# A change to a kernel

A Trainium2 kernel in raw Bass. Each change is traced through the code before it is run; then its result is given, and at the end why.

## The inputs

From the reference program:

~~~python
kernel_name = 'mk_adaln_attn_ffn_d2_seqx_r4_903e4a'
~~~

The reference program's inputs, by name, type and shape:

~~~text
x: float32 [8, 512, 256]
cond_1024: float32 [8, 256]
L0_cond_weight: float32 [1, 256, 256, 1]
L0_attn_adj_rows: int32 [32768]
L0_attn_adj_cols: int32 [32768]
L0_attn_adj_vals: float32 [32768]
L0_attn_wq: float32 [256, 64]
L0_attn_wk: float32 [256, 64]
L0_attn_wv_w: float32 [256, 256]
L0_attn_wv_b: float32 [256]
L0_attn_qkv_w: float32 [256, 1536]
L0_attn_out_w: float32 [512, 256]
L0_attn_out_b: float32 [256]
L0_attn_conv_w: float32 [8, 1, 33, 1]
L0_cond2_Wx: float32 [256, 1024]
L0_cond2_Wh: float32 [256, 1024]
L0_cond2_b: float32 [1024]
L0_ffn_Wq: float32 [256, 1024]
L0_ffn_bq: float32 [1024]
L0_ffn_Wk: float32 [256, 1024]
L0_ffn_bk: float32 [1024]
L0_ffn_Wv: float32 [256, 1024]
L0_ffn_bv: float32 [1024]
L0_ffn_Wr: float32 [256, 16]
L0_ffn_br: float32 [16]
L0_ffn_Wo: float32 [256, 256]
L0_ffn_bo: float32 [256]
L1_cond_base_up: float32 [256, 256]
L1_cond_base_down: float32 [256, 256]
L1_cond_ln_gamma: float32 [256]
L1_cond_ln_beta: float32 [256]
L1_cond_W1: float32 [256, 256]
L1_cond_bias1: float32 [256]
L1_cond_W2: float32 [256, 8192]
L1_cond_bias2: float32 [8192]
L1_attn_norm_weight: float32 [256]
L1_attn_w_qkv: float32 [3072, 256]
L1_attn_w_out: float32 [256, 1024]
L1_attn_persist_mem: float32 [16, 4, 64]
L1_cond2_Wx: float32 [256, 256]
L1_cond2_Wh: float32 [256, 256]
L1_cond2_b: float32 [256]
L1_ffn_gate_w: float32 [256, 16]
L1_ffn_gate_b: float32 [16]
L1_ffn_shared_wg: float32 [256, 128]
L1_ffn_shared_wu: float32 [256, 128]
L1_ffn_shared_wd: float32 [128, 256]
L1_ffn_experts_wg: float32 [16, 256, 128]
L1_ffn_experts_wu: float32 [16, 256, 128]
L1_ffn_experts_wd: float32 [16, 128, 256]
~~~

## The kernel

This version passes the check below. Parts that the changes do not touch are left out, as marked.

~~~python
import concourse.bass as bass
from concourse import mybir
from contextlib import ExitStack, contextmanager
import numpy as np
P=128
F32=mybir.dt.float32; F16=mybir.dt.float16; BF16=mybir.dt.bfloat16; U32=mybir.dt.uint32
ALU = mybir.AluOpType
ACT = mybir.ActivationFunctionType
X_AX=mybir.AxisListType.X
NB,T,D,NH=8,512,256,256
C=16
I=128; NE=16; NX=NE+1
HEADS,DH,PM=16,64,4
# ... lines 14 to 19 left out
LH,LMK,TAPS,PINV=8,64,33,6
LI=LH*DH; LP=LH//2; GROUP=T//LMK; EDGES=32768; ECH=EDGES//P; EGRP=4; WIN=P+TAPS-1
# ... lines 22 to 36 left out
def make_ident(nc, ident):
    with ExitStack() as ctx:
        s=ctx.enter_context(semaphores(nc,"ident_"))("step")
        with nc.Block() as blk:
            @blk.gpsimd
            def _(pool):
                nc.gpsimd.memset(ident[:,:],0.0).then_inc(s,1)
                pool.wait_ge(s,1)
                nc.gpsimd.affine_select(out=ident[:,:],in_=ident[:,:],compare_op=ALU.not_equal,fill=1.0,base=0,pattern=[[-1,P]],channel_multiplier=1).then_inc(s,1)
                pool.wait_ge(s,2)
def dense_stage(nc, XT, HT, x, xT, condT, wT_in, h0T, lm, loads):
    with ExitStack() as ctx:
        sb=lambda n,s,d=F32: ctx.enter_context(nc.sbuf_tensor("mod_"+n,s,d))
        sem=ctx.enter_context(semaphores(nc,"mod_"))
        XB=4; WB=3
        W=sb("W",[P,2,D]); xn=sb("xn",[P,XB,2,2*D]); wy=sb("wy",[P,WB,2,D]); sq=sb("sq",[P,2,2,D]); rt=sb("rt",[P,2,D]); dn=sb("dn",[P,2,D]); eps=sb("eps",[P,1]); ones=sb("ones",[P,P]); ysc=sb("ysc",[P,2,NB])
        ps_n=ctx.enter_context(nc.psum_tensor("mod_ps_n",[P,2,512],F32)); ps_d=ctx.enter_context(nc.psum_tensor("mod_ps_d",[P,2,2,512],F32))
        x_in=[sem(f"x_in{i}") for i in range(XB)]; w_in,h_in,xt_in,rest_in,const,yscaled,modded,squared,summed,rooted,inverted,mixed,kept,meaned=[sem(n) for n in "w_in,h_in,xt_in,rest_in,const,yscaled,modded,squared,summed,rooted,inverted,mixed,kept,meaned".split(",")]
        block=ctx.enter_context(nc.Block())
        @block.sync
        def _(sp):
# ... lines 58 to 63 left out
            for dst,src in loads: sp.dma_start(dst,src).then_inc(rest_in,16)
# ... lines 65 to 90 left out
        def _(act):
            act.wait_ge(const,2); act.wait_ge(yscaled,1); act.wait_ge(w_in,16)
            def modulate(b):
                if b>=WB: act.wait_ge(mixed,b-WB+1)
                for k in range(2): nc.scalar.activation(wy[:,b%WB,k],W[:,k],ACT.Copy,scale=ysc[:,k,b:b+1]).then_inc(modded,1)
# ... lines 96 to 121 left out
def nystrom_stage(nc, HT, lm, wqkv, out_w, out_b, conv, xg, ident, taps_dram):
    with ExitStack() as ctx:
        sb=lambda n,s,d=F32: ctx.enter_context(nc.sbuf_tensor("lm_"+n,s,d))
        v=sb("v",[P,4,LI]); A1T=sb("A1T",[P,LP,T]); A3T=sb("A3T",[P,4,LP,P]); A2b=sb("A2b",[P,LP,P]); i3=sb("i3",[P,LP]); rs=sb("rs",[P,1]); bd=sb("bd",[P,P]); taps=sb("taps",[P,LH,WIN])
        with ExitStack() as c1:
            sb1=lambda n,s,d=F32: c1.enter_context(nc.sbuf_tensor("land_"+n,s,d))
            sem1=c1.enter_context(semaphores(nc,"land_"))
            qbd=sb1("qbd",[P,LP,NB,P]); kl=sb1("kl",[P,LP,NB*LMK]); klbd=sb1("klbd",[P,LP,P])
            qT=sb1("qT",[P,LP,T]); kT=sb1("kT",[P,LP,T]); A1=sb1("A1",[P,4,LI]); A2=sb1("A2",[P,LP,NB*LMK]); A3=sb1("A3",[P,LP,T])
            mx=sb1("mx",[P,3,LP,8]); s1=sb1("s1",[P,2,LP,8]); cm=sb1("cm",[P,LP+2]); m2=sb1("m2",[1,8]); line=sb1("line",[LH,P-1+WIN]); one=sb1("one",[1,P])
            A=c1.enter_context(nc.psum_tensor("land_A",[P,4,512],F32)); B=c1.enter_context(nc.psum_tensor("land_B",[P,4,512],F32))
            const,dv,ac,st,conv_in,line_out,taps_in,zeroed=[sem1(n) for n in "const,dv,ac,st,conv_in,line_out,taps_in,zeroed".split(",")]
            block=c1.enter_context(nc.Block())
            @block.gpsimd
            def _(pool):
# ... lines 137 to 140 left out
                nc.gpsimd.memset(bd[:,:],0.0).then_inc(const,1)
                nc.gpsimd.memset(A2b[:,:,:],0.0).then_inc(const,1)
                pool.wait_ge(const,5)
                for h in range(2): nc.gpsimd.memset(bd[h*DH:(h+1)*DH,h*DH:(h+1)*DH],1.0).then_inc(const,1)
            @block.sync
            def _(sp):
# ... lines 147 to 149 left out
                sp.dma_start(taps_dram,line[:,:].rearrange("h (a l) -> h a l",a=1).broadcast_to([LH,P,P-1+WIN])).then_inc(line_out,16)
# ... lines 151 to 155 left out
            def _(dve):
                c_=[0]
                def step(i):
                    c_[0]+=1; i.then_inc(dv,1); dve.wait_ge(dv,c_[0])
# ... lines 160 to 165 left out
                def soft(ps,dst,w,done):
                    r=lambda a: a.rearrange("p j (b m) -> p j b m",m=LMK)
                    for j in range(LP): i=nc.vector.tensor_reduce(out=mx[:,w,j],in_=ps[:,j].rearrange("p (b m) -> p b m",m=LMK),axis=X_AX,op=ALU.max)
                    step(i)
                    for j in range(LP): i=nc.vector.tensor_tensor(dst[:,j].rearrange("p (b m) -> p b m",m=LMK),ps[:,j].rearrange("p (b m) -> p b m",m=LMK),mx[:,w,j:j+1].rearrange("p a b -> p b a").broadcast_to([P,8,LMK]),ALU.subtract)
                    step(i)
                    dve.wait_ge(ac,done)
                    for j in range(LP): i=nc.vector.tensor_reduce(out=s1[:,w,j],in_=dst[:,j].rearrange("p (b m) -> p b m",m=LMK),axis=X_AX,op=ALU.add)
                    step(i)
                    step(nc.vector.reciprocal(s1[:,w],s1[:,w]))
                    for j in range(LP): i=nc.vector.tensor_tensor(dst[:,j].rearrange("p (b m) -> p b m",m=LMK),dst[:,j].rearrange("p (b m) -> p b m",m=LMK),s1[:,w,j:j+1].rearrange("p a b -> p b a").broadcast_to([P,8,LMK]),ALU.mult)
# ... lines 177 to 184 left out
                dve.wait_ge(ac,6)
                step(nc.vector.reciprocal(i3[:,:],mx[:,2,:,2]))
# ... lines 187 to 192 left out
                step(nc.vector.tensor_copy(A3T[:,:,:,:],B[:,:,:].rearrange("p t (j m) -> p t j m",j=LP)))
# ... lines 194 to 197 left out
                for h in range(2): i=nc.vector.tensor_copy(A2b[h*DH:(h+1)*DH,:,h*DH:(h+1)*DH],A2[h*DH:(h+1)*DH,:,0:LMK])
                step(i)
                dve.wait_ge(st,13)
                step(nc.vector.tensor_copy(rs[:,:],A[:,1,0:1]))
            @block.scalar
            def _(act):
                act.wait_ge(const,5); act.wait_ge(st,1)
                for h in range(2):
                    for j in range(LP):
                        i=nc.scalar.activation(qbd[h*DH:(h+1)*DH,j,:,h*DH:(h+1)*DH],A[h*DH:(h+1)*DH,j].rearrange("p (b m) -> p b m",m=LMK),ACT.Copy,scale=DH**-0.5/GROUP)
                i.then_inc(ac,1)
                act.wait_ge(st,3)
                nc.scalar.activation(qT[:,:,:],A[:,:,:],ACT.Copy,scale=DH**-0.5).then_inc(ac,1)
                act.wait_ge(st,5)
                nc.scalar.activation(v[:,:,:],A[:,:,:],ACT.Copy).then_inc(ac,1)
                act.wait_ge(dv,4)
                nc.scalar.activation(A2[:,:,:],A2[:,:,:],ACT.Exp).then_inc(ac,1)
                act.wait_ge(dv,9)
                nc.scalar.activation(A1[:,:,:],A1[:,:,:],ACT.Exp).then_inc(ac,1)
                act.wait_ge(dv,14)
                for j in range(LP): i=nc.scalar.activation(A3[:,j],B[:,j],ACT.Exp,bias=mx[:,2,j,1:2],accum_out=mx[:,2,j,2:3])
                i.then_inc(ac,1)
                act.wait_ge(st,10)
                nc.scalar.activation(A1T[:,:,:],A[:,:,:],ACT.Copy).then_inc(ac,1)
            @block.tensor
            def _(pe):
                def proj(ps,part,src):
                    for j in range(LP):
                        for k in range(2): i=nc.tensor.matmul(ps[:,j,:],wqkv[:,k,part*LI+j*P:part*LI+(j+1)*P],src[k],start=(k==0),stop=(k==1))
# ... lines 227 to 230 left out
                pe.wait_ge(ac,1); proj(A,0,tok)
                pe.wait_ge(dv,1); proj(B,1,tok)
                pe.wait_ge(ac,2)
                for t in range(4):
                    for k in range(2): i=nc.tensor.matmul(A[:,t,:],HT[:,k,0,t*P:(t+1)*P],wqkv[:,k,2*LI:3*LI],start=(k==0),stop=(k==1))
                i.then_inc(st,1)
                pe.wait_ge(dv,2)
                for j in range(LP):
                    for b in range(NB): i=nc.tensor.matmul(B[:,j,b*LMK:(b+1)*LMK],qbd[:,j,b],kl[:,j,b*LMK:(b+1)*LMK],start=True,stop=True)
                i.then_inc(st,1)
                pe.wait_ge(ac,3)
                for t in range(4):
                    for j in range(LP): i=nc.tensor.matmul(A[:,t,j*P:(j+1)*P],qT[:,j,t*P:(t+1)*P],klbd[:,j],start=True,stop=True)
                i.then_inc(st,1)
                pe.wait_ge(dv,4)
                for j in range(LP): i=nc.tensor.matmul(B[:,j,:],qbd[:,j,0],kT[:,j],start=True,stop=True)
                i.then_inc(st,1)
                pe.wait_ge(dv,13); pe.wait_ge(ac,6); pe.wait_ge(const,7)
                for j in range(LP): i=nc.tensor.matmul(B[:,j,:],bd[:,:],A2[:,j],start=True,stop=True)
                i.then_inc(st,1)
                for j in range(LP):
                    for t in range(4): i=nc.tensor.transpose(A[:,j,t*P:(t+1)*P],A1[:,t,j*P:(j+1)*P],ident[:,:])
                i.then_inc(st,1)
                pe.wait_ge(dv,16)
                for t in range(4):
                    for j in range(LP): i=nc.tensor.transpose(B[:,t,j*P:(j+1)*P],A3[:,j,t*P:(t+1)*P],ident[:,:])
                i.then_inc(st,1)
                pe.wait_ge(dv,17); pe.wait_ge(ac,7)
                for q in range(2): i=nc.tensor.transpose(A[0:1,0,q*P:(q+1)*P],cm[:,q:q+1],ident[:,:])
                i.then_inc(st,1)
                pe.wait_ge(dv,21)
                nc.tensor.matmul(A[:,1,0:1],one[:,:],m2[:,3:4],start=True,stop=True).then_inc(st,1)
        with ExitStack() as c2:
            sb2=lambda n,s,d=F32: c2.enter_context(nc.sbuf_tensor("pinv_"+n,s,d))
# ... lines 265 to 344 stand in the diff
        sb=lambda n,s,d=F32: ctx.enter_context(nc.sbuf_tensor("adj_"+n,s,d))
        sem=ctx.enter_context(semaphores(nc,"adj_"))
        ones=sb("ones",[P,P]); alpha=sb("alpha",[P,T]); wv=sb("wv",[P,2,D]); bv=sb("bv",[P,2])
        EB=4; en=sb("en",[P,EB,2,T]); enced=sem("enced")
        def at_b(X,b): return X[:,:,b,:]
        with ExitStack() as c1:
            sb1=lambda n,s,d=F32: c1.enter_context(nc.sbuf_tensor("edge_"+n,s,d))
            sem1=c1.enter_context(semaphores(nc,"edge_"))
            wq=sb1("wq",[P,2,2*DH]); wk=sb1("wk",[P,2,DH]); enc=sb1("enc",[P,2,T]); q2=sb1("q2",[P,T]); k16=sb1("k16",[P,4,2,DH],F16)
            ri=sb1("ri",[P,ECH],I32); rf=sb1("rf",[P,ECH]); va=sb1("va",[P,ECH]); ci=sb1("ci",[NGRP,CPG],I32); cf=sb1("cf",[NGRP,CPG],F16)
            io_i=sb1("io_i",[P,T],I32); iot=sb1("iot",[P,T],F16); pc_i=sb1("pc_i",[P,4],I32); pc=sb1("pc",[P,4])
            cb=sb1("cb",[P,2,PRE*CPG],F16); CT=sb1("CT",[P,PRE,4,CPG],F16); R=sb1("R",[P,PRE,EGRP,T],F16)
            NA=2; ND=EGRP-NA
            dist=sb1("dist",[P,NA,T],F16); kv=sb1("kv",[P,2,EGRP,DH]); kvp=sb1("kvp",[P,2,EGRP,2,DH],F16); zl=sb1("zl",[P,P],F16); zr=sb1("zr",[P,T],F16)
            pr=sb1("pr",[P,T]); st=sb1("st",[P,4])
            ps_q=c1.enter_context(nc.psum_tensor("edge_q",[P,512],F32)); ps_k=c1.enter_context(nc.psum_tensor("edge_k",[P,512],F32)); ps_g=c1.enter_context(nc.psum_tensor("edge_g",[P,2,512],F32)); ps_s=c1.enter_context(nc.psum_tensor("edge_s",[P,512],F32)); ps_a=c1.enter_context(nc.psum_tensor("edge_a",[P,512],F32))
            w_in,cols_i,rows_i,cols_out,const,enc_made,proj,khi,prep,matched,gathered,weighed,high,low,placed,total,products,spread,maxed,exped,alphad,dvp=[sem1(n) for n in "w_in,cols_i,rows_i,cols_out,const,enc_made,proj,khi,prep,matched,gathered,weighed,high,low,placed,total,products,spread,maxed,exped,alphad,dvp".split(",")]
            onehot=sem1("onehot"); act_onehot=sem1("act_onehot"); apart=sem1("apart"); spread_in=[sem1(f"spread_in{i}") for i in range(2)]; pool_passed=sem1("pool_passed"); pe_passed=sem1("pe_passed")
            NL=NGRP//PRE
            block=c1.enter_context(nc.Block())
            @block.sync
            def _(sp):
                c1.enter_context(nc.allow_non_contiguous_dma(reason="a few small vectors"))
                sp.dma_start(ci[:,:],cols_in.rearrange("(g e) -> g e",e=CPG)).then_inc(cols_i,16)
                for h in range(2): sp.dma_start(wq[:,:,h*DH:(h+1)*DH],wq_w.rearrange("(k p) n -> p k n",p=P)).then_inc(w_in,16)
                sp.dma_start(wk[:,:,:],wk_w.rearrange("(k p) n -> p k n",p=P)).then_inc(w_in,16)
                sp.dma_start(ri[:,:],rows_in).then_inc(rows_i,16)
                sp.dma_start(va[:,:],vals_in).then_inc(rows_i,16)
                sp.dma_start(wv[:,:,:],wv_w.rearrange("(k p) n -> p k n",p=P)).then_inc(w_in,16)
# ... lines 374 to 378 left out
                for l in range(NL):
                    if l>1: sp.wait_ge(matched,(l-1)*PRE)
                    sp.dma_start(cb[:,l%2],src[l:l+1,:].broadcast_to([P,PRE*CPG])).then_inc(spread_in[l%2],16)
            @block.gpsimd
            def _(pool):
# ... lines 384 to 388 left out
                for k in range(2): i=nc.gpsimd.tensor_tensor(enc[:,k],HT[:,k,0,:],xg[:,k],ALU.add)
                i.then_inc(enc_made,1)
                for q in range(EB): nc.gpsimd.tensor_tensor(en[:,q],at_b(HT,q),xg[:,:,:],ALU.add).then_inc(enced,1)
# ... lines 392 to 395 left out
            def _(dve):
                c_=[0]
                def step(i):
                    c_[0]+=1; i.then_inc(dvp,1); dve.wait_ge(dvp,c_[0])
# ... lines 400 to 416 left out
                def weigh_keys(n):
                    u=n%2
                    dve.wait_ge(gathered,n+1)
                    nc.vector.tensor_tensor(kv[:,u],ps_g[:,u,0:EGRP*DH].rearrange("p (c d) -> p c d",d=DH),va[:,n*EGRP:(n+1)*EGRP].rearrange("p (c a) -> p c a",a=1).broadcast_to([P,EGRP,DH]),ALU.mult).then_inc(weighed,1)
# ... lines 421 to 435 left out
            def _(act):
                act.wait_ge(proj,2)
                nc.scalar.activation(q2[:,:],ps_q[:,:],ACT.Copy)
                nc.scalar.activation(k16[:,:,0],ps_k[:,0:4*DH].rearrange("p (t d) -> p t d",t=4),ACT.Copy).then_inc(khi,1)
                act.wait_ge(dvp,1)
                def match(n):
                    if n: act.wait_ge(act_onehot,n)
                    for c in range(NA): i=nc.scalar.activation(dist[:,c],iot[:,:],ACT.Abs,scale=-1.0,bias=rf[:,n*EGRP+ND+c:n*EGRP+ND+c+1])
# ... lines 444 to 446 left out
                    nc.scalar.activation(R[:,n%PRE,ND:EGRP],dist[:,:,:],ACT.Relu,scale=-1.0,bias=1.0).then_inc(act_onehot,1)
                match(0)
                for n in range(NGRP):
                    if n+1<NGRP: match(n+1)
                    act.wait_ge(weighed,n+1)
                    nc.scalar.activation(kvp[:,n%2,:,0],kv[:,n%2],ACT.Copy).then_inc(high,1)
                act.wait_ge(maxed,2)
                nc.scalar.activation(alpha[:,:],ps_a[:,:],ACT.Exp,scale=DH**-0.5,bias=st[:,1:2],accum_out=st[:,2:3]).then_inc(exped,1)
# ... lines 455 to 484 left out
        value,xled,sigd,squared,diffed,moved,mixed,doubled=[sem(n) for n in "value,xled,sigd,squared,diffed,moved,mixed,doubled".split(",")]
# ... lines 486 to 519 left out
        def _(act):
            nc.scalar.activation(sg[:,0,0,0:1],bv[:,0:1],ACT.Sigmoid).then_inc(sigd,1)
            for b in range(NB):
# ... lines 523 to 525 left out
                nc.scalar.activation(sg[:,b%2],xl[:,b%2],ACT.Sigmoid,scale=-1.0).then_inc(sigd,1)
# ... lines 527 to 529 left out
        def _(pool):
            for b in range(NB):
                pool.wait_ge(moved,b+1)
                nc.gpsimd.tensor_tensor(df[:,b%3],df[:,b%3],en[:,b%EB],ALU.add).then_inc(mixed,1)
                if b+EB<NB:
                    pool.wait_ge(mixed,b+1)
                    nc.gpsimd.tensor_tensor(en[:,b%EB],at_b(HT,b+EB),xg[:,:,:],ALU.add).then_inc(enced,1)
def lstm_stage(nc, XT, HT, wx, wh, bias, h0T, g, W2, ident, T=T):
    with ExitStack() as ctx:
# ... lines 539 to 552 left out
        x_staged=sem("x_staged"); x_hi=sem("x_hi"); cell_cleared=sem("cell_cleared"); zeroed=sem("zeroed"); zeros=sb("zeros",[P,C,NB]); x_fp32=sem("x_fp32"); xf=sb("xf",[P,2,C,NB]); split=sem("split"); hi_ready=sem("hi_ready"); wsplit=sem("wsplit"); h0split=sem("h0split"); x_projected=sem("x_projected")
# ... lines 554 to 566 left out
        def gate_bank(st,bank): return banks[:,st,bank,0:(4 if bank==0 else 2)*C*NB].rearrange("p (n s b) -> p n s b",s=C,b=NB)
        def column(bank,n): return ((0,128,768,896),(256,384),(512,640))[bank][n]
# ... lines 569 to 600 left out
        def _(pe):
            def project(st,half,bank,n):
                col=column(bank,n); steps=slice(half*HALF,(half+1)*HALF); out=gate_bank(st,bank)[:,n,steps]
                nc.tensor.matmul(out, bp[:,col:col+128], ones[:,:], start=(half==0 and n==0),stop=False,skip_group_check=True)
# ... lines 605 to 617 left out
            for half in range(2):
                for tile in TILES: last=project(0,half,*tile)
# ... lines 620 to 623 left out
            def recur(st,cs,tiles,hi):
                for k in range(2):
                    for bank,n in tiles:
                        col=column(bank,n); out=gate_bank(st,bank)[:,n,cs]
# ... lines 628 to 652 left out
        def _(act):
            nc.scalar.activation(wxp[:,0],wx[:,:,:],ACT.Copy).then_inc(w_hi,1)
            nc.scalar.activation(whp[:,0],wh[:,:,:],ACT.Copy).then_inc(w_hi,1)
            nc.scalar.activation(tc[:,:,:],h0T[:,:,:],ACT.Sigmoid)
            act.wait_ge(cell_cleared,2)
            with loop(nc,act,NIT) as it:
                for s in range(2*C):
                    st,cs=divmod(s,C)
                    act.wait_ge(ig_ready, it*2*C+s+1)
                    nc.scalar.activation(ig[:,:,:].rearrange("p g (u b) -> p (g u) b",u=2), gate_bank(st,0)[:,:,cs], ACT.Tanh, scale=0.5).then_inc(ig_tanh,1)
# ... lines 663 to 667 left out
                    nc.scalar.activation(tc[:,:,:].rearrange("p u b -> p (u b)"), cell, ACT.Tanh, scale=0.5).then_inc(tanh_ready,1)
        @block.vector
        def _(dve):
# ... lines 671 to 686 left out
            with loop(nc,dve,NIT) as it:
                for s in range(2*C):
# ... lines 689 to 697 left out
                    nc.vector.tensor_tensor(hist[:,:,s],og[:,:,:],tc[:,:,:],ALU.mult).then_inc(split,1)
                    dve.wait_ge(split,it*2*C+s+1)
                    nc.vector.tensor_tensor(hp[:,:,1],hist[:,:,s],hp[:,:,0],ALU.subtract).then_inc(h_ready,1)
            dve.wait_ge(generated,NIT+1)
            for q in range(4):
                for k in range(2):
                    at=(q*2+k)*BR
                    nc.vector.tensor_tensor(wT[:,q,k,:].rearrange("p (b r) -> p b r",r=RANK),ps_w[:,at:at+BR].rearrange("p (r b) -> p b r",b=NB),b2[:,q,k:k+1,:].broadcast_to([P,NB,RANK]),ALU.add).then_inc(biased,1)
# ... lines 706 to 708 left out
def attention_core(nc, XT, HT, c_):
    NP_,BPI,PM,rope=c_.pairs,c_.batch_per_turn,c_.pm,c_.rope
    W_=NP_*P
    S=NP_*BPI
# ... lines 713 to 731 left out
    with ExitStack() as ctx:
        sb=lambda n,s,d=F32: ctx.enter_context(nc.sbuf_tensor(c_.name+"_"+n,s,d))
        sem=ctx.enter_context(semaphores(nc,c_.name+"_"))
# ... lines 735 to 737 left out
        QK=sb("QK",[P,4,2,2,PM+T],F16)
# ... lines 739 to 747 left out
        h_hi,h_ready,cleared,proj,evac,turned,summed,hi,lo,pm_kept=[sem(n) for n in "h_hi,h_ready,cleared,proj,evac,turned,summed,hi,lo,pm_kept".split(",")]
        v_done,v_hi,v_low,o_low=[sem(n) for n in "v_done,v_hi,v_low,o_low".split(",")]
        tail_in=[sem(f"tail_in{i}") for i in range(4)] if rope else None
        s_done,maxed,m_step,m_ready,m_turned,m_copied=[sem(n) for n in "s_done,maxed,m_step,m_ready,m_turned,m_copied".split(",")]
        st_done,exped,p_low,pv_done,inverted,o_ready,o_turned,o_kept=[sem(n) for n in "st_done,exped,p_low,pv_done,inverted,o_ready,o_turned,o_kept".split(",")]
# ... lines 753 to 762 left out
        def _(pe):
            pe.wait_ge(cleared,6)
            def project(it,j):
                n,what=divmod(j,2); m=n%NP_
                pe.wait_ge(evac,it*2*S+j)
                if what==0:
                    pe.wait_ge(added[0],batches_out(it,n-2))
                    if m==0:
                        pe.wait_ge(h_ready,2*(it*BPI+n//NP_)+2)
                        if not rope: pe.wait_ge(c_.w_ready,it*BPI+n//NP_+1)
# ... lines 773 to 847 left out
            def outputs(it,n,m,pairs):
# ... lines 849 to 856 left out
                if pairs[-1]==NP_-1: last.then_inc(o_done[m],1)
# ... lines 858 to 902 left out
        def _(dve):
# ... lines 904 to 911 left out
            def rotate(it,j):
# ... lines 913 to 918 left out
                else:
                    if j>1: dve.wait_ge(lo,it*2*S+j-1)
                    dve.wait_ge(proj,it*2*S+j+1)
                    nc.vector.tensor_scalar(rot_of(j),pj[:,:],c_.bias(batch(it,n),what,n%NP_),c_.gate(batch(it,n),n%NP_),ALU.add,ALU.mult).then_inc(evac,1)
# ... lines 923 to 952 left out
            def normalise(it,n):
# ... lines 954 to 958 left out
                nc.vector.tensor_tensor(o32[:,:,:,:].rearrange("p a h d -> p h a d"),sums[:,:,:,0:DH],inv[:,:,:].rearrange("p h (a o) -> p h a o",o=1).broadcast_to([P,2,QT,DH]),ALU.mult).then_inc(o_ready,1)
# ... lines 960 to 962 left out
            def add_outputs(it,n,m):
# ... lines 964 to 966 left out
                else: nc.vector.scalar_tensor_tensor(out=sliced(XT,m,b),in0=src[:,:],scalar=c_.bo[:,m:m+1],in1=sliced(XT,m,b),op0=ALU.add,op1=ALU.add).then_inc(added[m],1)
# ... lines 968 to 1010 left out
        def _(act):
            act.wait_ge(cleared,6)
            def high(it,j):
                n,what=divmod(j,2)
                if what and rope: nc.scalar.activation(QK[:,n%4,1,:,0:PM],c_.pmk[:,n%NP_],ACT.Copy).then_inc(pm_kept,1)
                act.wait_ge(summed if rope else evac,it*2*S+j+1)
                dst=QK[:,n%4,1,0,PM:PM+T] if what else QK[:,n%4,0,0,0:T]
                nc.scalar.activation(dst,rot_of(j),ACT.Copy).then_inc(hi,1)
            def keep_max(it,n):
                act.wait_ge(m_turned,it*S+n+1)
                nc.scalar.activation(mT[:,:],mtp[:,0:T],ACT.Copy).then_inc(m_copied,1)
# ... lines 1022 to 1033 left out
            def high_values(it,n):
                act.wait_ge(v_done,it*S+n+1)
                nc.scalar.activation(V[:,n%4,0:QT,0,:,0:DH],vo[:,:].rearrange("p (t h d) -> p t h d",t=QT,h=2),ACT.Copy).then_inc(v_hi,1)
            def keep_outputs(it,n):
                act.wait_ge(o_turned,it*S+n+1)
                if rope: nc.scalar.activation(ao[:,n%NP_,0,:],vo[:,:],ACT.Copy).then_inc(o_kept,1)
                else: nc.scalar.activation(ao[:,n%NP_,:],vo[:,:],ACT.Identity,scale=c_.gate(batch(it,n),n%NP_),bias=c_.gated_bias(batch(it,n),n%NP_)).then_inc(o_kept,1)
            def high_tokens(it,n):
                if n>=NP_*HB: act.wait_ge(v_done,it*S+(n//NP_-HB+1)*NP_)
                for k in range(2):
                    nc.scalar.activation(h_of(n)[:,0,k,PM:PM+T],sliced(HT,k,batch(it,n)),ACT.Copy).then_inc(h_hi,1)
# ... lines 1045 to 1072 left out
        def _(pool):
            def turn(it,j):
                pool.wait_ge(evac,it*2*S+j+1)
                nc.gpsimd.tensor_tensor(ab[:,1],ab[:,1],c_.tab[:,1],ALU.mult).then_inc(turned,1)
            def sum_up(it,j):
                if j: pool.wait_ge(lo,it*2*S+j)
                pool.wait_ge(turned,it*2*S+j+1)
                nc.gpsimd.tensor_tensor(rot_of(j),ab[:,0],ab[:,1],ALU.add).then_inc(summed,1)
            def low(it,j):
                n,what=divmod(j,2)
                pool.wait_ge(hi,it*2*S+j+1)
                dst=QK[:,n%4,what,:,PM:PM+T] if what else QK[:,n%4,0,:,0:T]
                nc.gpsimd.tensor_tensor(dst[:,1],rot_of(j),dst[:,0],ALU.subtract).then_inc(lo,1)
# ... lines 1086 to 1106 left out
def attention_stage(nc, XT, HT, w_qkvT, w_outT, pmT, pmV, rope, ident, tails):
    with ExitStack() as ctx:
# ... lines 1109 to 1113 left out
        after=sb("after",[P,P],BF16); ones=sb("ones",[P,P],BF16); identb=sb("identb",[P,P],BF16); identh=sb("identh",[PMR,P],F16)
        with ExitStack() as c1:
# ... lines 1116 to 1119 left out
            ps=c1.enter_context(nc.psum_tensor("attw_ps",[TR,2,512],F32))
            sem1=c1.enter_context(semaphores(nc,"attw_"))
            ld=[sem1(f"chunk_loaded{i}") for i in range(NCH)]; wo_in=sem1("wo_loaded"); tab_in=sem1("table_loaded"); ldk=sem1("memory_keys_loaded"); hi=sem1("hi"); lo=sem1("lo"); g=sem1("masks"); pmh=sem1("pmh"); wo_hi=sem1("wo_hi")
            last_tokens=sem1("last_tokens"); projected=sem1("projected"); kept_hi=sem1("kept_hi"); kept_lo=sem1("kept_lo"); written=sem1("written")
# ... lines 1124 to 1140 left out
            def _(pe):
                pe.wait_ge(last_tokens,3)
                for j in range(2):
# ... lines 1144 to 1148 left out
                    m.then_inc(projected,1)
            @block.scalar
            def _(act):
                for i,c in enumerate(ORDER):
                    act.wait_ge(ld[c],16)
                    nc.scalar.activation(w[:,0,:,c*512:(c+1)*512],st[:,c],ACT.Copy).then_inc(hi,1)
                    if i in (2,3):
                        act.wait_ge(projected,i-1)
                        nc.scalar.activation(kept[:,0,(i-2)*512:(i-1)*512],ps[:,i-2],ACT.Copy).then_inc(kept_hi,1)
                act.wait_ge(wo_in,16)
                nc.scalar.activation(wo[:,0],wo32[:,:,:],ACT.Copy).then_inc(wo_hi,1)
            @block.vector
            def _(dve):
# ... lines 1162 to 1167 left out
                nc.vector.tensor_copy(identb[:,:],ident[:,:]).then_inc(pmh,1)
                nc.vector.memset(pmv[:,:,:],0.0).then_inc(pmh,1)
                for i,c in enumerate(ORDER):
                    dve.wait_ge(hi,i+1)
                    nc.vector.tensor_tensor(w[:,1,:,c*512:(c+1)*512],st[:,c],w[:,0,:,c*512:(c+1)*512],ALU.subtract).then_inc(lo,1)
                    if i in (2,3):
                        dve.wait_ge(kept_hi,i-1)
                        at=slice((i-2)*512,(i-1)*512)
                        nc.vector.tensor_tensor(kept[:,1,at],ps[:,i-2],kept[:,0,at],ALU.subtract).then_inc(kept_lo,1)
# ... lines 1177 to 1189 left out
                def step(i):
                    n[0]+=1; i.then_inc(g,1); pool.wait_ge(g,n[0])
# ... lines 1192 to 1208 left out
def ffn0_stage(nc, XT, HT, Wq,bq,Wk,bk,Wv,bv,Wr,br,Wo,bo, ident, g_dram, i_dram):
    with ExitStack() as ctx:
# ... lines 1211 to 1215 left out
        with ExitStack() as c1:
# ... lines 1217 to 1220 left out
            ld,ldb,ids,mean,lgd,dv,ex,den,wr_out,picked,bl,e0s,all_biases,spread=[sem(n) for n in "ld,ldb,ids,mean,lgd,dv,ex,den,wr_out,picked,bl,e0s,all_biases,spread".split(",")]
            block=c1.enter_context(nc.Block())
            @block.sync
            def _(sp):
# ... lines 1225 to 1231 left out
                sp.wait_ge(dv,8)
                sp.dma_start(i_dram,ti[:,0:K0].bitcast(I32)).then_inc(wr_out,16)
                sp.wait_ge(dv,12)
# ... lines 1235 to 1237 left out
                for h in range(2):
                    sp.dma_start(gate[h*DH:(h+1)*DH,:,:],g_dram.rearrange("b (n h) -> h b n",h=2)[h:h+1].broadcast_to([DH,NB,NP0])).then_inc(bl,16)
                sp.dma_start(idb[:,:],i_dram.rearrange("(a b) k -> a (b k)",a=1).broadcast_to([P,NB*K0])).then_inc(spread,16)
# ... lines 1241 to 1253 left out
            def _(act):
                act.wait_ge(dv,4)
                nc.scalar.activation(dist[:,:],lg[:,:],ACT.Exp,bias=sc[:,0:1],accum_out=sc[:,1:2]).then_inc(ex,1)
                act.wait_ge(dv,9)
# ... lines 1258 to 1260 left out
            def _(dve):
                n=[0]
                def step(i):
                    n[0]+=1; i.then_inc(dv,1); dve.wait_ge(dv,n[0])
# ... lines 1265 to 1314 left out
        def high_weights(act,b,n):
            act.wait_ge(w_loaded,(b+1)*16*3*K0)
            nc.scalar.activation(c.w_of(n)[:,0],wst[:,:,:],ACT.Copy).then_inc(w_hi,1)
# ... lines 1318 to 1322 left out
def cond1_stage(nc, XT, HT, g):
    BR=NB*RANK
    with ExitStack() as ctx:
# ... lines 1326 to 1328 left out
        XB=3
# ... lines 1330 to 1332 left out
        w_hi,w_lo,x_hi,x_first,x_lo,u_done,u_hi,u_lo,mid_done,mid_hi,gelled,mid_lo,v_done,v_hi,v_lo,o_done,added,squared,summed,rooted,inverted,scaled=[sem(n) for n in "w_hi,w_lo,x_hi,x_first,x_lo,u_done,u_hi,u_lo,mid_done,mid_hi,gelled,mid_lo,v_done,v_hi,v_lo,o_done,added,squared,summed,rooted,inverted,scaled".split(",")]
# ... lines 1334 to 1392 left out
        def _(dve):
# ... lines 1394 to 1413 left out
            def normalise(b):
                dve.wait_ge(rooted,b+1)
                if b: dve.wait_ge(scaled,b)
                nc.vector.reciprocal(rr[:,:],rs[:,:]).then_inc(inverted,1)
# ... lines 1418 to 1438 left out
        def _(act):
            def high_x(b):
                if b>=XB: act.wait_ge(mid_done,b-XB+1)
                nc.scalar.activation(xh[:,b%XB,0],XT[:,:,b,:],ACT.Copy).then_inc(x_hi,1)
            nc.scalar.activation(wT16[:,0],wT[:,1:3],ACT.Copy).then_inc(w_hi,1)
            high_x(0)
            nc.scalar.activation(down16[:,0],down[:,:,:],ACT.Copy).then_inc(w_hi,1)
            nc.scalar.activation(wR16[:,0],wR[:,:,:],ACT.Copy).then_inc(w_hi,1)
            high_x(1)
            nc.scalar.activation(up16[:,0],up[:,:,:],ACT.Copy).then_inc(w_hi,1)
            for s in range(SLOTS):
# ... lines 1450 to 1453 left out
                if s>=3:
                    act.wait_ge(summed,s-2)
                    if s>=4: act.wait_ge(inverted,s-3)
                    nc.scalar.activation(rs[:,:],ps_n[:,:],ACT.Sqrt,scale=1.0/D,bias=eps[:,0:1]).then_inc(rooted,1)
# ... lines 1458 to 1474 left out
def rnn_dispatch_stage(nc, XT, HT, Wx, Wh, bias, h0T, gate_w, gate_b, swg, swu, swd, ewg, ewu, ewd, ident, wall, tile_row, last_row, group_experts, pad, pad_row, rows_dram):
    with ExitStack() as ctx:
# ... lines 1477 to 1481 left out
        ps=lambda n: ctx.enter_context(nc.psum_tensor("rnn_"+n,[P,512],F32))
# ... lines 1483 to 1501 left out
        up_done=sem("up_done"); up_sig=sem("up_sig"); product=sem("product"); hid_hi=sem("hid_hi"); hid_lo=sem("hid_lo"); acc_done=sem("acc_done"); kept=sem("kept")
        tagged=[sem(f"tagged{c}") for c in range(2)]; sent=[sem(f"sent{c}") for c in range(2)]; dv=sem("dv"); first_rows=sem("first_rows"); dve_passed=sem("dve_passed"); pool_passed=sem("pool_passed")
# ... lines 1504 to 1527 left out
        def _(pool):
# ... lines 1529 to 1535 left out
            def stage(st,half,done):
                n=0
                for par in range(2):
                    for k in range(2):
                        src=XT[:,k,:,:].rearrange("p b (s q) -> p q s b",q=2)[:,par]
                        n+=1
                        nc.gpsimd.tensor_copy(xf[:,k,par], src[:,bass.ds(half,C//2),:]).then_inc(x_fp32,1)
# ... lines 1543 to 1600 left out
        def _(pe):
# ... lines 1602 to 1642 left out
            def step(half,cs,st,first=False):
                par=cs%2; j=cs//2
                for hpart,ready,wparts in ((0,hi_ready,(0,1)),(1,h_ready,(0,))):
                    if not (first and cs==0): pe.wait_ge(ready, half*C+cs)
                    for k in range(2):
                        for u in range(2):
                            for wpart in wparts:
                                last=nc.tensor.matmul(pre(st,par)[:,u,j], whp[:,wpart,k,u*P:u*P+P], hp[:,k,hpart], start=False,stop=True,skip_group_check=True)
                last.then_inc(pre_ready,1)
            def project_next(half,cs,st):
                if cs<14:
                    if cs==0: pe.wait_ge(x_staged, half*4+8)
# ... lines 1655 to 1665 left out
            with loop(nc,pe,NL) as it:
                for q in range(2):
                    half,st=it*2+q+1,1-q
# ... lines 1669 to 1679 left out
        def _(act):
            def high_weights(buf,x,q):
                dst=wall[:,0,x,q*D:(q+1)*D] if isinstance(x,int) else wall[:,0,bass.ds(x,1),q*D:(q+1)*D].rearrange("p a n -> p (a n)")
                nc.scalar.activation(dst,wst[:,buf,q*D:(q+1)*D],ACT.Copy).then_inc(w_hi,1)
            def tile_work(cs,tile,sp):
                if cs==0:
                    act.wait_ge(h_fp32,tile*C+C)
                    nc.scalar.activation(hs[:,0],hist[:,:,sp].rearrange("p k b s -> p k (b s)"),ACT.Copy).then_inc(hs_hi,1)
# ... lines 1688 to 1690 left out
                if cs==4:
                    act.wait_ge(row_turned,tile+1)
                    act.wait_ge(sent[1],16*tile+16)
                    nc.scalar.activation(xrow[:,sp,:].bitcast(F16)[:,0:D],pr[:,0:D],ACT.Copy).then_inc(row_hi,1)
# ... lines 1695 to 1697 left out
                if cs==11:
                    act.wait_ge(product,tile+1)
                    nc.scalar.activation(hid[:,0],tg[:,:],ACT.Copy).then_inc(hid_hi,1)
                if cs==15:
                    act.wait_ge(acc_done,tile+1)
                    to=base[:,tile] if isinstance(tile,int) else base[:,bass.ds(tile,1)].rearrange("p a d -> p (a d)")
                    nc.scalar.activation(to,pa,ACT.Copy).then_inc(kept,1)
            def step(half,cs,st):
                par=cs%2; j=cs//2
                act.wait_ge(pre_ready, half*C+cs+1)
                nc.scalar.activation(hp[:,:,0], pre(st,par)[:,:,j], ACT.Tanh).then_inc(hi_ready,1)
                nc.scalar.activation(hist[:,:,st,:,cs], pre(st,par)[:,:,j], ACT.Tanh).then_inc(h_fp32,1)
# ... lines 1710 to 1719 left out
            with loop(nc,act,NL) as it:
                for q in range(2):
                    half,st,tile=it*2+q+1,1-q,it*2+q
# ... lines 1723 to 1733 left out
        def _(dve):
# ... lines 1735 to 1737 left out
            def done(i): n[0]+=1; i.then_inc(dv,1)
            def after(): dve.wait_ge(dv,at[0]+n[0])
            def low_weights(buf,x,q,count):
                dve.wait_ge(w_hi,count)
                dst=[wall[:,part,x,q*D:(q+1)*D] if isinstance(x,int) else wall[:,part,bass.ds(x,1),q*D:(q+1)*D].rearrange("p a n -> p (a n)") for part in range(2)]
                nc.vector.tensor_tensor(dst[1],wst[:,buf,q*D:(q+1)*D],dst[0],ALU.subtract).then_inc(w_lo,1)
# ... lines 1744 to 1799 left out
            def step(half,cs,st):
                dve.wait_ge(h_fp32, half*C+cs+1)
                nc.vector.tensor_tensor(hp[:,:,1], hist[:,:,st,:,cs], hp[:,:,0], ALU.subtract).then_inc(h_ready,1)
# ... lines 1803 to 1837 left out
            with loop(nc,dve,NL) as it:
                for q in range(2):
                    half,st,tile=it*2+q+1,1-q,it*2+q
# ... lines 1841 to 1873 left out
def expert_stage(nc, XT, HT, ident, wall, tile_row, last_row, group_experts, pad, pad_row, rows_dram, found_dram, out):
# ... lines 1875 to 1877 left out
    with ExitStack() as c2:
        sb2=lambda n,s,d=F32: c2.enter_context(nc.sbuf_tensor("exp_"+n,s,d))
        sem2=c2.enter_context(semaphores(nc,"exp_"))
        G=4; NG=MAXT//G; NF=FULL//G; NC=NT//G; XB=6; YB=4
        ps=lambda n,s,d=F32: c2.enter_context(nc.psum_tensor("exp_"+n,s,d))
        px=[ps(f"turned{i}",[P,2,4,P],F16) for i in range(2)]; ph=[ps(f"hg{i}",[P,512]) for i in range(2)]; pu=[ps(f"hu{i}",[P,512]) for i in range(2)]; pd=[ps(f"out{i}",[P,2,D]) for i in range(2)]
        identh=sb2("identh",[P,P],F16)
        xt=sb2("xt",[P,XB,G,ROW],I32); xT=sb2("xT",[P,2,G,4,P],F16); si=sb2("silu",[P,2,512]); tg=sb2("tg",[P,2,512]); hid=sb2("hid",[P,2,2,512],F16)
# ... lines 1886 to 2038 left out
            def step(i):
                n[0]+=1; i.then_inc(dv,1); dve.wait_ge(dv,n[0])
# ... lines 2041 to 2145 left out
~~~

## The check

Each version is built for the chip and then run in the instruction-level simulator with its race detector on. The run must end, and the outputs must be finite and agree with the reference within bounds. A version can fail by a data race, a semaphore race, a deadlock, NaN or inf, wrong values, a read of memory that it has not written, or a refusal by the build. The simulator fills memory that was never written with NaN and refuses most reads of bytes that still belong to an earlier tile.

## Change 1, to the kernel above

~~~diff
--- before.py
+++ after.py
@@ -265,80 +265,92 @@
             sem2=c2.enter_context(semaphores(nc,"pinv_"))
             xt=sb2("xt",[P,LP,P]); z=sb2("z",[P,LP,P]); zt=sb2("zt",[P,LP,P]); y=sb2("y",[P,LP,P]); r=sb2("r",[P,LP,P]); t1=sb2("t1",[P,LP,P]); t2=sb2("t2",[P,LP,P]); o=sb2("o",[P,LP,T])
             ps=[c2.enter_context(nc.psum_tensor(f"pinv_ps{i}",[P,512],F32)) for i in range(4)]; po=c2.enter_context(nc.psum_tensor("pinv_po",[P,4,512],F32))
-            dv,ac,st=[sem2(n) for n in ("dv","ac","st")]
-            idl=ident[:,:].rearrange("p (a n) -> p a n",a=1).broadcast_to([P,LP,P])
-            f=lambda a: a.rearrange("p j n -> p (j n)")
-            g=lambda a: a.rearrange("p (j n) -> p j n",j=LP)
+            HP=LP//2; HW=HP*P
+            made=[sem2(f"made{g}") for g in range(2)]; y_made=[sem2(f"y_made{g}") for g in range(2)]; copied=[sem2(f"copied{g}") for g in range(2)]; product=[sem2(f"product{g}") for g in range(2)]
+            turned,weighted,t1_made,inverse_out,t2_made,values_out,o_copied,projected=[sem2(n) for n in "turned,weighted,t1_made,inverse_out,t2_made,values_out,o_copied,projected".split(",")]
+            idl=ident[:,:].rearrange("p (a n) -> p a n",a=1).broadcast_to([P,HP,P])
+            def bank(g,i): return (ps[i][:,0:HW],po[:,i,0:HW])[g]
+            def half(x,g): return x[:,g*HP:(g+1)*HP].rearrange("p j n -> p (j n)")
+            def pairs(x,g): return x[:,g*HP:(g+1)*HP]
+            def by_pair(x): return x.rearrange("p (j n) -> p j n",j=HP)
             block=c2.enter_context(nc.Block())
             @block.tensor
             def _(pe):
-                def prod(dst,l,rr):
-                    for j in range(LP): i=nc.tensor.matmul(dst[:,j*P:(j+1)*P],l[:,j],rr[:,j],start=True,stop=True)
-                    i.then_inc(st,1)
-                for j in range(LP): i=nc.tensor.transpose(ps[0][:,j*P:(j+1)*P],A2b[:,j],ident[:,:])
-                i.then_inc(st,1)
+                def prod(g,i,l,rr):
+                    for j in range(HP): last=nc.tensor.matmul(bank(g,i)[:,j*P:(j+1)*P],l[:,g*HP+j],rr[:,g*HP+j],start=True,stop=True)
+                    last.then_inc(product[g],1)
+                for g in range(2):
+                    for j in range(HP): i=nc.tensor.transpose(bank(g,0)[:,j*P:(j+1)*P],A2b[:,g*HP+j],ident[:,:])
+                    i.then_inc(turned,1)
                 for j in range(LP):
                     for t in range(4): i=nc.tensor.matmul(ps[3][:,j*P:(j+1)*P],A3T[:,t,j],v[:,t,j*P:(j+1)*P],start=(t==0),stop=(t==3))
-                i.then_inc(st,1)
-                pe.wait_ge(dv,3)
+                i.then_inc(weighted,1)
                 for it in range(PINV):
-                    n=3+5*it
-                    pe.wait_ge(dv,n); prod(ps[0],xt,z)
-                    pe.wait_ge(dv,n+2); prod(ps[1],y,r)
-                    pe.wait_ge(dv,n+3)
-                    if it: pe.wait_ge(ac,it)
-                    prod(ps[2],y,r)
-                    pe.wait_ge(dv,n+4)
-                    prod(ps[1],zt,r)
-                    prod(ps[2],r,zt)
-                pe.wait_ge(dv,3+5*PINV); pe.wait_ge(ac,PINV)
-                prod(ps[0],zt,t1)
-                pe.wait_ge(dv,4+5*PINV)
+                    for g in range(2):
+                        pe.wait_ge(made[g],1+4*it)
+                        if it: pe.wait_ge(copied[g],it)
+                        prod(g,0,xt,z)
+                    for g in range(2):
+                        pe.wait_ge(y_made[g],it+1); pe.wait_ge(made[g],4*it+2)
+                        prod(g,1,y,r)
+                    for g in range(2):
+                        pe.wait_ge(made[g],4*it+3)
+                        prod(g,2,y,r)
+                    for g in range(2):
+                        pe.wait_ge(made[g],4*it+4)
+                        prod(g,1,zt,r)
+                        prod(g,2,r,zt)
+                pe.wait_ge(t1_made,1)
+                for g in range(2):
+                    pe.wait_ge(copied[g],PINV); pe.wait_ge(made[g],1+4*PINV)
+                for j in range(LP): i=nc.tensor.matmul(ps[0][:,j*P:(j+1)*P],zt[:,j],t1[:,j],start=True,stop=True)
+                i.then_inc(inverse_out,1)
+                pe.wait_ge(t2_made,1)
                 for j in range(LP):
                     nc.tensor.matmul(po[:,j,:],t2[:,j],A1T[:,j],start=True,stop=False,skip_group_check=True)
                     for t in range(4):
                         a=TAPS//2 if t==0 else 0; e=WIN-TAPS//2 if t==3 else WIN
                         for h in range(2): i=nc.tensor.matmul(po[h*DH:(h+1)*DH,j,t*P-TAPS//2+a:t*P-TAPS//2+e],v[:,t,j*P+h*DH:j*P+(h+1)*DH],taps[:,2*j+h,a:e],start=False,stop=(t==3),skip_group_check=True)
-                i.then_inc(st,1)
-                pe.wait_ge(ac,1+PINV)
+                    i.then_inc(values_out,1)
                 for q in range(2):
-                    for j in range(LP): i=nc.tensor.matmul(ps[q][:,:],out_w[:,j,q*P:(q+1)*P],o[:,j],start=(j==0),stop=(j==LP-1))
-                i.then_inc(st,1)
+                    for j in range(LP):
+                        if q==0: pe.wait_ge(o_copied,j+1)
+                        i=nc.tensor.matmul(ps[1+q][:,:],out_w[:,j,q*P:(q+1)*P],o[:,j],start=(j==0),stop=(j==LP-1))
+                    i.then_inc(projected,1)
             @block.vector
             def _(dve):
-                c_=[0]
-                def step(i):
-                    c_[0]+=1; i.then_inc(dv,1); dve.wait_ge(dv,c_[0])
-                dve.wait_ge(st,1)
-                nc.vector.tensor_copy(f(xt),ps[0][:,:])
-                nc.vector.tensor_scalar(f(z),ps[0][:,:],rs[:,0:1],None,ALU.mult)
-                step(nc.vector.tensor_scalar(f(zt),f(A2b),rs[:,0:1],None,ALU.mult))
-                dve.wait_ge(st,2)
-                for j in range(LP): i=nc.vector.scalar_tensor_tensor(out=t1[:,j],in0=ps[3][:,j*P:(j+1)*P],scalar=i3[:,j:j+1],in1=bd[:,:],op0=ALU.mult,op1=ALU.mult)
-                step(i); step(nc.vector.tensor_copy(r[:,:,:],z[:,:,:]))
+                for g in range(2):
+                    dve.wait_ge(turned,g+1)
+                    nc.vector.tensor_copy(half(xt,g),bank(g,0))
+                    nc.vector.tensor_scalar(half(z,g),bank(g,0),rs[:,0:1],None,ALU.mult)
+                    nc.vector.tensor_scalar(half(zt,g),half(A2b,g),rs[:,0:1],None,ALU.mult).then_inc(made[g],1)
                 for it in range(PINV):
-                    s=2+5*it
-                    dve.wait_ge(st,s+1)
-                    step(nc.vector.tensor_copy(f(y),ps[0][:,:]))
-                    step(nc.vector.scalar_tensor_tensor(out=r[:,:,:],in0=idl,scalar=7.0,in1=y[:,:,:],op0=ALU.mult,op1=ALU.subtract))
-                    dve.wait_ge(st,s+2)
-                    step(nc.vector.scalar_tensor_tensor(out=r[:,:,:],in0=idl,scalar=15.0,in1=g(ps[1][:,:]),op0=ALU.mult,op1=ALU.subtract))
-                    dve.wait_ge(st,s+3)
-                    step(nc.vector.scalar_tensor_tensor(out=r[:,:,:],in0=idl,scalar=13.0,in1=g(ps[2][:,:]),op0=ALU.mult,op1=ALU.subtract))
-                    dve.wait_ge(st,s+4)
-                    step(nc.vector.tensor_scalar(f(z),ps[1][:,:],0.25,None,ALU.mult))
-                dve.wait_ge(st,2+5*PINV+1)
-                step(nc.vector.tensor_copy(f(t2),ps[0][:,:]))
-                dve.wait_ge(st,2+5*PINV+3)
-                for q in range(2): i=nc.vector.tensor_scalar(xg[:,q],ps[q][:,:],out_b[:,q:q+1],None,ALU.add)
-                step(i)
+                    for step,(i,c) in enumerate(((0,7.0),(1,15.0),(2,13.0))):
+                        for g in range(2):
+                            dve.wait_ge(product[g],5*it+step+1)
+                            if step==0: nc.vector.tensor_copy(half(y,g),bank(g,0)).then_inc(y_made[g],1)
+                            nc.vector.scalar_tensor_tensor(out=pairs(r,g),in0=idl,scalar=c,in1=by_pair(bank(g,i)),op0=ALU.mult,op1=ALU.subtract).then_inc(made[g],1)
+                        if it==0 and step==0:
+                            dve.wait_ge(weighted,1)
+                            for j in range(LP): i_=nc.vector.scalar_tensor_tensor(out=t1[:,j],in0=ps[3][:,j*P:(j+1)*P],scalar=i3[:,j:j+1],in1=bd[:,:],op0=ALU.mult,op1=ALU.mult)
+                            i_.then_inc(t1_made,1)
+                    for g in range(2):
+                        dve.wait_ge(product[g],5*it+4)
+                        nc.vector.tensor_scalar(half(z,g),bank(g,1),0.25,None,ALU.mult).then_inc(made[g],1)
+                dve.wait_ge(inverse_out,1)
+                nc.vector.tensor_copy(t2[:,:,:].rearrange("p j n -> p (j n)"),ps[0][:,:]).then_inc(t2_made,1)
+                for q in range(2):
+                    dve.wait_ge(projected,q+1)
+                    nc.vector.tensor_scalar(xg[:,q],ps[1+q][:,:],out_b[:,q:q+1],None,ALU.add)
             @block.scalar
             def _(act):
                 for it in range(PINV):
-                    act.wait_ge(st,2+5*it+5)
-                    nc.scalar.activation(f(zt),ps[2][:,:],ACT.Copy,scale=0.25).then_inc(ac,1)
-                act.wait_ge(st,2+5*PINV+2)
-                nc.scalar.activation(o[:,:,:],po[:,:,:],ACT.Copy).then_inc(ac,1)
+                    for g in range(2):
+                        act.wait_ge(product[g],5*it+5)
+                        nc.scalar.activation(half(zt,g),bank(g,2),ACT.Copy,scale=0.25).then_inc(copied[g],1)
+                for j in range(LP):
+                    act.wait_ge(values_out,j+1)
+                    nc.scalar.activation(o[:,j],po[:,j,:],ACT.Copy).then_inc(o_copied,1)
 def adjacency_stage(nc, XT, HT, xg, rows_in, cols_in, vals_in, wq_w, wk_w, wv_w, wv_b, cols_dram):
     I32=mybir.dt.int32
     with ExitStack() as ctx:
~~~

### Trace

1. Hunk by hunk.
   - Setup: `dv,ac,st` become per-half lists `made`, `y_made`, `copied`, `product`, plus eight single semaphores. `bank(g,i)` maps half 0 to `ps[i][:,0:256]` and half 1 to `po[:,i,0:256]`. With LP=4, HP=2 and HW=256.
   - PE: products and transposes are split by half. The t1 product stays whole in `ps[0]`, `values_out` increments per j, and the projection moves to `ps[1+q]`.
   - DVE: the start is split by half. `r` is formed straight from PSUM, `t1` moves into trip 0, and `xg` is written per q with no increment.
   - ACT: `zt` is copied per half and `o` per j.

2. PSUM space and banks. `ps` is four tensors of one 2 KiB bank each, and `po` is [P,4,512] fp32, which is four banks. That is eight banks, as before. Half 0 uses ps banks 0 to 2 and half 1 uses po banks 0 to 2. `ps[3]` holds only the weighted sum. No bank is shared between the halves, so one half's PE write cannot meet the other half's DVE or ACT read in a bank.

3. Shapes and operands. `idl` is [P,2,128], `by_pair(bank(g,i))` is [P,2,128] and `pairs(r,g)` is [P,2,128]. `half(x,g)` merges two adjacent blocks into [P,256], the width of `bank(g,0)`. In `in0=idl,...,in1=by_pair(bank(g,i))` one tensor input lies in PSUM and the other in SBUF. The Trainium skill's PSUM page allows a VectorE instruction at most one tensor input from PSUM, so this is legal. The fp32 outputs are in SBUF.

4. Start. PE transposes half 0 into `ps[0]` and increments `turned` to 1, then half 1 into po bank 0 for 2. DVE waits `turned,g+1`, then reads the bank twice and writes `xt`, `z` and `zt`. Only the third instruction increments `made[g]`. Could PE pass `made[g]>=1` before `xt` or `z` is complete? The VectorE queue is strict FIFO, and the VectorE page says the next op starts only once the pipe has emptied unless it is not held. The last instruction carries the increment, so its completion follows the two before it. The removed code grouped the same three instructions under one increment, and here none reads another's output. `rs` and `A2b` come from the earlier block.

5. Counts for trip 0, g=0. PE waits `made[0]>=1` and writes bank 0, giving product 1. DVE waits product>=1, copies y (y_made 1) and writes r=7I-bank (made 2). PE waits y_made>=1 and made>=2 and writes bank 1, giving product 2. DVE waits 2 and writes r (made 3). PE waits 3 and writes bank 2, giving product 3. DVE waits 3 and writes r (made 4). PE waits 4, then writes bank 1 (product 4) and bank 2 (product 5). DVE waits 4 and writes z (made 5). ACT waits 5 and writes zt (copied 1). Trip 1 begins with `made>=5` and `copied>=1`, which agrees.

6. Trip 3 and the last trip. Trip 3 starts at made 13 with product 15. Its DVE waits are 16, 17, 18 and 19, ACT waits 20, and made ends at 17. Trip 5 starts at made 21 and ends at 25, with product 30 and copied 6. The tail waits `copied[g],PINV`=6 and `made[g],1+4*PINV`=25. The counts close exactly.

7. Overwrites inside a trip. Is r overwritten while PE reads it?
   - The step 1 write waits product 5it+2, after `prod(g,1,y,r)`. The step 2 write waits 5it+3, after `prod(g,2,y,r)`. Step 0 of the next trip waits 5(it+1)+1, later than `prod(g,2,r,zt)`.
   - y is rewritten behind that same wait.
   - z is rewritten at 5it+4, after its reader at 5it+1.
   - zt is rewritten by ACT at 5it+5, after both of its readers.

   Matmuls complete in program order per the TensorE page, so these counts cover their reads.

8. Banks inside a trip.
   - Bank 1 is written a second time after `made>=4it+4`, and its reader set 4it+3.
   - Bank 2 is written a second time after 4it+4, which its reader itself set.
   - Bank 2 in the next trip needs ACT to be finished, and `if it: pe.wait_ge(copied[g],it)` at the trip head covers that.
   - Bank 1 in the next trip needs the z read, which `made>=1+4*it` covers.
   - Bank 0 is read by the y copy and then by r. The r increment follows both.
   - While PE writes bank 2 in the fifth product, DVE reads bank 1, a different bank.

9. `t1`. DVE waits `weighted,1` in trip 0. PE issues that increment before any trip, so nothing circular arises. It reads `ps[3]`, which nobody writes again. The loop variable `i_` keeps `i` and `c` intact. PE waits `t1_made>=1` before use.

10. Deadlock. In each phase PE serves g=0 then g=1, and DVE consumes in the same order. DVE's z pass for g=0 needs product[0]=5it+4, which PE issues after made[0]=4it+4, and that is set before DVE reaches the z pass. ACT never feeds DVE within a trip. No cycle is found.

11. Tail. The `ps[0]` matmul writes 512 columns, and the bank's last reader was step 0 of trip 5, well below made 25. DVE copies `t2` and PE waits `t2_made`. `po[:,j,:]` with start=True overwrites banks that half 1 used. Bank 1's reader is behind made[1]=25, bank 2's behind copied[1]=6, bank 0's earlier still, and bank 3 was unused. All are waited for before this point.

12. Values per j. `i.then_inc(values_out,1)` now sits inside the j loop, on the t=3, h=1 matmul, which is the last one into bank j. ACT reads `po[:,j,:]` at `values_out>=j+1` while PE fills bank j+1, so no bank is shared. Each bank has one start, in its first matmul, so no other bank's group clears its bits.

13. Projection. `ps[1]` is written first after `o_copied>=1`, then 2, 3 and 4. For q=1 all four have been waited for. The old readers of `ps[1]` (z, made[0]=25) and `ps[2]` (ACT, copied[0]=6) are done. DVE reads `ps[1]` after `projected>=1` while PE writes `ps[2]`, another bank.

14. The end of the block. The two `xg` writes carry neither an increment nor a wait, where the removed lines had `step(i)`. The next reader printed is `nc.gpsimd.tensor_tensor(enc[:,k],HT[:,k,0,:],xg[:,k],ALU.add)` in a later `nc.Block()`. Is that ordered? In the printed lines only the block boundary can do it. Its exit is not printed, and the Trainium skill does not say what it emits. The stages reuse SBUF and PSUM at these boundaries, which points to a full barrier. This stays the one open place.

15. Semaphores. Each is incremented by one engine only, in program order, and none is cleared in the printed lines. No wait can be met by a different increment. Names are distinct under the `pinv_` prefix, and the old `f`, `g`, `dv`, `ac`, `st` are not used again in this block.

16. Weighing. The arithmetic is unchanged: 7I-y, 15I-yr, 13I-yr and the 0.25 scaling. The riskiest new access is the reuse of po banks 0 to 2 by the value matmuls after half 1 has used them. It is closed by `pe.wait_ge(copied[g],PINV); pe.wait_ge(made[g],1+4*PINV)`. The unsignalled `xg` write leaves a small chance of a data race. The forecast is that the version passes.

Verdict before the run: it passes the check (chance of passing: 85 in 100).

### Result

The version passed the check. It also gave the right result on a Trainium2 chip.

## Why change 1 passed

A near version failed with a data race:

~~~text
PsumBankConflict: PSUM bank conflict (core 0): Activation READ(pinv_ps0) and the earlier DVE READ(pinv_ps0) both use PSUM bank 0, partitions 0-31, and nothing orders them: the earlier instruction is DVE instruction #115 and engine Activation is only synchronized with DVE instructions through #111.
[cut]
~~~

From that version to this one:

~~~diff
--- before.py
+++ after.py
@@ -267,5 +267,5 @@
             ps=[c2.enter_context(nc.psum_tensor(f"pinv_ps{i}",[P,512],F32)) for i in range(4)]; po=c2.enter_context(nc.psum_tensor("pinv_po",[P,4,512],F32))
             HP=LP//2; HW=HP*P
-            made=[sem2(f"made{g}") for g in range(2)]; copied=[sem2(f"copied{g}") for g in range(2)]; product=[sem2(f"product{g}") for g in range(2)]
+            made=[sem2(f"made{g}") for g in range(2)]; y_made=[sem2(f"y_made{g}") for g in range(2)]; copied=[sem2(f"copied{g}") for g in range(2)]; product=[sem2(f"product{g}") for g in range(2)]
             turned,weighted,t1_made,inverse_out,t2_made,values_out,o_copied,projected=[sem2(n) for n in "turned,weighted,t1_made,inverse_out,t2_made,values_out,o_copied,projected".split(",")]
             idl=ident[:,:].rearrange("p (a n) -> p a n",a=1).broadcast_to([P,HP,P])
@@ -289,7 +289,8 @@
                     for g in range(2):
                         pe.wait_ge(made[g],1+4*it)
+                        if it: pe.wait_ge(copied[g],it)
                         prod(g,0,xt,z)
                     for g in range(2):
-                        pe.wait_ge(copied[g],2*it+1); pe.wait_ge(made[g],4*it+2)
+                        pe.wait_ge(y_made[g],it+1); pe.wait_ge(made[g],4*it+2)
                         prod(g,1,y,r)
                     for g in range(2):
@@ -302,5 +303,5 @@
                 pe.wait_ge(t1_made,1)
                 for g in range(2):
-                    pe.wait_ge(copied[g],2*PINV); pe.wait_ge(made[g],1+4*PINV)
+                    pe.wait_ge(copied[g],PINV); pe.wait_ge(made[g],1+4*PINV)
                 for j in range(LP): i=nc.tensor.matmul(ps[0][:,j*P:(j+1)*P],zt[:,j],t1[:,j],start=True,stop=True)
                 i.then_inc(inverse_out,1)
@@ -328,4 +329,5 @@
                         for g in range(2):
                             dve.wait_ge(product[g],5*it+step+1)
+                            if step==0: nc.vector.tensor_copy(half(y,g),bank(g,0)).then_inc(y_made[g],1)
                             nc.vector.scalar_tensor_tensor(out=pairs(r,g),in0=idl,scalar=c,in1=by_pair(bank(g,i)),op0=ALU.mult,op1=ALU.subtract).then_inc(made[g],1)
                         if it==0 and step==0:
@@ -344,7 +346,4 @@
             def _(act):
                 for it in range(PINV):
-                    for g in range(2):
-                        act.wait_ge(product[g],5*it+1)
-                        nc.scalar.activation(half(y,g),bank(g,0),ACT.Copy).then_inc(copied[g],1)
                     for g in range(2):
                         act.wait_ge(product[g],5*it+5)
~~~

The place where this could most easily break is bank 0 of each half after the `xt`,`z` product. Two reads of it follow `product[g]` reaching `5*it+1`: one copies y to SBUF, the other forms `r` straight from PSUM. In the near version ACT made the copy, `nc.scalar.activation(half(y,g),bank(g,0),ACT.Copy)`. DVE formed `r` behind the same product count. Neither engine waited for the other, so both could be in the bank at once.

The message names exactly an Activation READ and an earlier DVE READ of `pinv_ps0`, with ACT synchronized only through DVE #111 and not #115. It does not name the lines; the `r` instruction of step 0 is the likely #115.

Here `if step==0: nc.vector.tensor_copy(half(y,g),bank(g,0)).then_inc(y_made[g],1)` puts both reads on DVE, and ACT no longer touches bank 0 in the trips. The deciding rule is the Trainium skill's PSUM page: two engines may not access one bank and quadrant at once, reads against reads included. The message agrees.

ACT's remaining read in a trip, bank 2 at `5*it+5`, follows `made[g]` at `4*it+4`, so DVE's step 2 read of that bank is finished. With ACT's y copy gone, `if it: pe.wait_ge(copied[g],it)` guards `zt` and bank 2 for the next trip.

The trace in hindsight. Step 8 decided it: "Bank 0 is read by the y copy and then by r", and step 5 has DVE make both. It closed the reuse by PE, but never asked whether two engines read that bank together, which is the risk the near version met. Step 16 ranked the later reuse of the po banks as riskiest instead.

The counts of steps 5 and 6 recount correctly, `made` 25, product 30 and `copied` 6 included. Step 14 rested on the unprinted block exit; the passing run settles that doubt for the simulator. On the chip, the result was right. Step 4 rested on FIFO order of the VectorE queue.

To carry over. When a change lets a second instruction read a PSUM bank and quadrant behind the same semaphore count, check that both readers sit on one engine or that something orders them, such as a wait; two unordered reads of it from ScalarE and VectorE conflict as well.
